# A change to a kernel

A Trainium2 kernel in Tile for eight cores. Each change is traced through the code before it is run; then its result is given, and at the end why.

## The inputs

From the reference program:

~~~python
kernel_name = 'mk_adaln_ffn_d2_seqx_r8_6ee376'
~~~

The reference program's inputs, by name, type and shape, before any split over the cores:

~~~text
x: bfloat16 [32, 128, 128]
fside_BxS_0: bfloat16 [32, 128]
cond_1024: bfloat16 [32, 128]
L0_cond_coeffs: bfloat16 [3, 3, 3]
L0_ffn_Wg: bfloat16 [128, 8]
L0_ffn_bg: bfloat16 [8]
L0_ffn_W1: bfloat16 [8, 128, 256]
L0_ffn_b1: bfloat16 [8, 256]
L0_ffn_W2: bfloat16 [8, 256, 128]
L0_ffn_b2: bfloat16 [8, 128]
L1_cond_Wx: bfloat16 [128, 128]
L1_cond_Wh: bfloat16 [128, 128]
L1_cond_b: bfloat16 [128]
L1_ffn_ln_scale: bfloat16 [128]
L1_ffn_ln_bias: bfloat16 [128]
L1_ffn_gate_w: bfloat16 [8, 128]
L1_ffn_Wg: bfloat16 [8, 128, 256]
L1_ffn_Wu: bfloat16 [8, 128, 256]
L1_ffn_Wd: bfloat16 [8, 256, 128]
L1_ffn_sWg: bfloat16 [128, 256]
L1_ffn_sWu: bfloat16 [128, 256]
L1_ffn_sWd: bfloat16 [256, 128]
~~~

## The kernel

This version passes the check below.

~~~python
import numpy as np
import ml_dtypes
from concourse import mybir
F32 = mybir.dt.float32
BF = mybir.dt.bfloat16
FP16 = mybir.dt.float16
AF = mybir.ActivationFunctionType
OP = mybir.AluOpType
AX = mybir.AxisListType
E = 8
D = 128
NB = 32
W = 2 * NB
FIRST = 3
SWEEPS = 7
def input_shard_spec():
    b = ("core_a", "core_b", "hbm")
    return {
        "x": (b, None, None),
        "fside_BxS_0": (b, None),
        "cond_1024": (b, None),
    }
def _bc(ap, n):
    return ap.unsqueeze(len(ap.shape)).to_broadcast(list(ap.shape) + [n])
def _top2_gates(nc, pool, pre, lg, inv_t, eps, gt):
    v = nc.vector
    t3 = lambda n: pool.tile([128, 2, E], F32, name=pre + n)
    t2 = lambda n: pool.tile([128, 2], F32, name=pre + n)
    z, s2, rd = t2("z"), t2("s2"), t2("rd")
    mx, d, th, sel, den, ex, es = (t3(n) for n in "mx d th sel den ex es".split())
    for r in range(2):
        v.max(out=mx[:, r, :], in_=lg[:, r, :])
    yield
    v.tensor_tensor(d[:], lg, _bc(mx[:, :, 0], E), OP.subtract)
    nc.scalar.activation(th[:], d[:], AF.Tanh, scale=0.5 * inv_t)
    yield
    v.tensor_tensor(sel[:], lg, _bc(mx[:, :, 1], E), OP.is_ge)
    yield
    v.tensor_scalar(den[:], th[:], -1.0, 1.0, OP.mult, OP.add)
    yield
    v.reciprocal(den[:], den[:])
    yield
    v.scalar_tensor_tensor(ex[:], th[:], 1.0, den[:], OP.add, OP.mult)
    yield
    v.tensor_tensor(es[:], ex[:], sel[:], OP.mult)
    yield
    v.tensor_reduce(z[:], ex[:], AX.X, OP.add)
    v.tensor_reduce(s2[:], es[:], AX.X, OP.add)
    yield
    v.scalar_tensor_tensor(rd[:], z[:], float(eps), s2[:], OP.mult, OP.add)
    yield
    v.reciprocal(rd[:], rd[:])
    yield
    v.tensor_tensor(gt, es[:], _bc(rd[:], E), OP.mult)
    yield
def kernel(tc, ins, outs):
    nc = tc.nc
    out = outs[0]
    v, s, pe, g = nc.vector, nc.scalar, nc.tensor, nc.gpsimd
    const_np = np.zeros((128, 140), np.float32)
    const_np[:, :128] = np.eye(128)
    for n in range(4):
        for a in range(3):
            for b in range(3):
                r = n * 9 + a * 3 + b
                const_np[r, 128:132] = (a >= 1, a == 0, a == 2, a != 2)
                const_np[r, 132:136] = (b >= 1, b == 0, b == 2, b != 2)
                const_np[r, 136 + n] = 1
    const_d = nc.inline_tensor(const_np.astype(ml_dtypes.bfloat16), "constbf")
    with tc.sbuf_pool(name="const", bufs=1) as cp, tc.sbuf_pool(name="work", bufs=1) as wp, \
            tc.sbuf_pool(name="rot", bufs=3) as rp, tc.psum_pool(name="ps", bufs=1) as pp:
        def A(shape=(128, 512), dt=F32, name="pA"):
            return pp.tile(list(shape), dt, name=name, tag="A", bufs=5)
        f, c = ins["fside_BxS_0"], ins["cond_1024"]
        FC = [cp.tile([36, 128], BF, name=f"FC{i}") for i in range(2)]
        nc.sync.dma_start(out=FC[1][:], in_=c[:, :].unsqueeze(1).to_broadcast([4, 9, 128]))
        CT = cp.tile([128, 140], BF, name="CT")
        nc.scalar.dma_start(out=CT[:], in_=const_d[:])
        nc.sync.dma_start(out=FC[0][:], in_=f[:, :].unsqueeze(1).to_broadcast([4, 9, 128]))
        I = CT[:, 0:128]
        mk = CT[0:36, 128:140]
        cf = cp.tile([36, 3], BF, name="cf")
        nc.gpsimd.dma_start(
            out=cf[:], in_=ins["L0_cond_coeffs"][:, :, :].rearrange("a b c -> (a b) c").unsqueeze(0).to_broadcast([4, 9, 3])
        )
        X = []
        for h in range(2):
            xt = cp.tile([128, 2, D], BF, name=f"X{h}")
            nc.scalar.dma_start(
                out=xt[:], in_=ins["x"][2 * h:2 * h + 2, :, :].flatten().rearrange("(p r d) -> p r d", p=128, r=2)
            )
            X.append(xt)
        s.preload_act_table(AF.Gelu)
        W1 = cp.tile([128, E, 256], BF, name="W1")
        W2 = cp.tile([128, E, 2, D], BF, name="W2")
        w1v = ins["L0_ffn_W1"][:, :, :].rearrange("e d h -> d e h")
        w2v = ins["L0_ffn_W2"][:, :, :].rearrange("e (p c) d -> p e c d", c=2)
        b1r = cp.tile([8, 256], BF, name="b1r")
        b2r = cp.tile([8, D], BF, name="b2r")
        nc.sync.dma_start(out=b1r[:], in_=ins["L0_ffn_b1"][:, :])
        nc.sync.dma_start(out=W1[:, 0:4, :], in_=w1v[:, 0:4, :])
        nc.sync.dma_start(out=W2[:, 0:4], in_=w2v[:, 0:4])
        nc.sync.dma_start(out=W1[:, 4:8, :], in_=w1v[:, 4:8, :])
        nc.sync.dma_start(out=W2[:, 4:8], in_=w2v[:, 4:8])
        nc.sync.dma_start(out=b2r[:], in_=ins["L0_ffn_b2"][:, :])
        Wg0 = cp.tile([128, E], BF, name="Wg0")
        nc.gpsimd.dma_start(out=Wg0[:], in_=ins["L0_ffn_Wg"][:, :])
        dz = cp.tile([128, 512], BF, name="dz")
        v.memset(dz[:], 0.0)
        bgp = cp.tile([128, 2, E], BF, name="bgp")
        v.memset(bgp[:], 0.0)
        nc.gpsimd.dma_start(out=bgp[0:1, :, :], in_=ins["L0_ffn_bg"][:].unsqueeze(0).to_broadcast([2, E]).unsqueeze(0))
        Wx = cp.tile([128, 128], BF, name="Wx")
        Wh = cp.tile([128, 128], BF, name="Wh")
        nc.sync.dma_start(out=Wx[:], in_=ins["L1_cond_Wx"][:, :])
        nc.sync.dma_start(out=Wh[:], in_=ins["L1_cond_Wh"][:, :])
        bpad = cp.tile([128, 128], BF, name="bpad")
        v.memset(bpad[:], 0.0)
        nc.gpsimd.dma_start(out=bpad[0:1, :], in_=ins["L1_cond_b"][:].unsqueeze(0))
        hc4 = cp.tile([4, 128], BF, name="hc4")
        nc.gpsimd.dma_start(out=hc4[:], in_=c[:, :])
        Wg = cp.tile([128, 9, 256], BF, name="Wg")
        Wu = cp.tile([128, 9, 256], BF, name="Wu")
        Wd = cp.tile([128, 9, 2, D], BF, name="Wd")
        gwr = cp.tile([8, 128], BF, name="gwr")
        nc.gpsimd.dma_start(out=gwr[:], in_=ins["L1_ffn_gate_w"][:, :])
        lnr = cp.tile([2, 128], BF, name="lnr")
        nc.gpsimd.dma_start(out=lnr[0:1, :], in_=ins["L1_ffn_ln_scale"][:].unsqueeze(0))
        nc.gpsimd.dma_start(out=lnr[1:2, :], in_=ins["L1_ffn_ln_bias"][:].unsqueeze(0))
        nc.gpsimd.dma_start(out=Wg[:, 8, :], in_=ins["L1_ffn_sWg"][:, :])
        nc.gpsimd.dma_start(out=Wu[:, 8, :], in_=ins["L1_ffn_sWu"][:, :])
        nc.gpsimd.dma_start(out=Wd[:, 8], in_=ins["L1_ffn_sWd"][:, :].rearrange("(p c) d -> p c d", c=2))
        nc.gpsimd.dma_start(out=Wg[:, 0:8, :], in_=ins["L1_ffn_Wg"][:, :, :].rearrange("e d h -> d e h"))
        nc.gpsimd.dma_start(out=Wu[:, 0:8, :], in_=ins["L1_ffn_Wu"][:, :, :].rearrange("e d h -> d e h"))
        nc.gpsimd.dma_start(out=Wd[:, 0:8], in_=ins["L1_ffn_Wd"][:, :, :].rearrange("e (p c) d -> p e c d", c=2))
        e0 = cp.tile([128, 128], BF, name="e0")
        v.memset(e0[:], 0.0)
        v.memset(e0[0:1, :], 1.0)
        ones16 = cp.tile([128, 256], BF, name="ones16")
        v.memset(ones16[:], 1.0)
        one1 = cp.tile([128, 1], FP16, name="one1")
        v.memset(one1[:], 1.0)
        mh = cp.tile([128, 2], F32, name="mh")
        g.memset(mh[:], -0.5)
        m128 = cp.tile([128, 128], F32, name="m128")
        g.memset(m128[:], 1.0 / 128)
        F36 = cp.tile([36, 3, 128], BF, name="F36")
        G36 = cp.tile([36, 2, 256], BF, name="G36")
        b1T = cp.tile([128, 2, 8], F32, name="b1T")
        h0T = cp.tile([128, 4], FP16, name="h0T")
        class Half:
            pass
        a, b = Half(), Half()
        for h, z in enumerate((a, b)):
            z.h = h
            z.xT = cp.tile([128, 256], BF, name=f"xT{h}")
            z.dW = cp.tile([128, 256], BF, name=f"dW{h}")
            z.gt0 = cp.tile([128, 2, E], F32, name=f"gtA{h}")
            z.gt1 = cp.tile([128, 2, E], F32, name=f"gtB{h}")
            z.yT = cp.tile([128, 256], BF, name=f"yT{h}")
            z.xp = cp.tile([128, 256], FP16, name=f"xp{h}")
            z.H = cp.tile([128, 256], FP16, name=f"H{h}")
            z.ends = [cp.tile([128, 2, NB + 1], FP16, name=f"end{h}{i}") for i in range(2)]
            z.mine = cp.tile([128, 2, D], BF, name=f"mine{h}")
            z.pend = []
        y1 = [wp.tile([36, 128], BF, name=f"y1{i}") for i in range(2)]
        y2 = [wp.tile([36, 128], BF, name=f"y2{i}") for i in range(2)]
        def warm(n):
            wz = A(name="wz")
            for _ in range(n):
                pe.matmul(wz[:], dz[:, 0:128], dz[:], start=True, stop=True)
        def powers():
            for i in (1, 0):
                v.tensor_scalar(y1[i][:], FC[i][:], mk[:, 4 * i:4 * i + 1], mk[:, 4 * i + 1:4 * i + 2], OP.mult, OP.add)
                v.tensor_scalar(y2[i][:], FC[i][:], mk[:, 4 * i + 2:4 * i + 3], mk[:, 4 * i + 3:4 * i + 4], OP.mult, OP.add)
                if i == 1:
                    gtab(0)
                    gtab(1)
            for i in (2, 1, 0):
                v.scalar_tensor_tensor(F36[:, i, :], y1[0][:], cf[:, i:i + 1], y2[0][:], OP.mult, OP.mult)
        def gtab(n):
            gv = G36[:, n // 2].rearrange("p (c n q) -> p n c q", c=2, n=2)[:, n % 2]
            v.scalar_tensor_tensor(gv, y1[1][:].rearrange("p (q c) -> p c q", c=2), mk[:, 8 + n:9 + n],
                                   y2[1][:].rearrange("p (q c) -> p c q", c=2), OP.mult, OP.mult)
        def transp(z):
            wps = A((128, 256), BF, name="wps")
            for r in range(2):
                pe.transpose(wps[:, r * 128:(r + 1) * 128], X[z.h][:, r, :], I)
            s.copy(z.xT[:], wps[:])
        def cond(z):
            h = z.h
            P01 = A((128, 2, 256), name="P01")
            P2 = A((128, 256), name="P2")
            for i in (2, 1, 0):
                pe.matmul(P2[:] if i == 2 else P01[:, i, :], F36[:, i, :], G36[:, h, :], start=True, stop=True)
            yield
            ta = wp.tile([128, 256], F32, name=f"ta{h}")
            v.tensor_tensor(ta[:], z.xT[:], P2[:], OP.mult)
            yield
            v.tensor_tensor(ta[:], ta[:], P01[:, 1, :], OP.add)
            yield
            v.tensor_tensor(ta[:], ta[:], z.xT[:], OP.mult)
            yield
            v.tensor_tensor(z.dW[:], ta[:], P01[:, 0, :], OP.add)
            yield
        def router0(z):
            h = z.h
            lp = A((128, 2, E), name="lp")
            pe.matmul(lp[:].rearrange("p r e -> p (r e)"), e0[:], bgp[:].rearrange("p r e -> p (r e)"), start=True,
                      stop=False, skip_group_check=True)
            for r in range(2):
                pe.matmul(lp[:, r, :], z.dW[:, r * 128:(r + 1) * 128], Wg0[:], start=False, stop=r == 1,
                          skip_group_check=True)
            lg = wp.tile([128, 2, E], F32, name=f"lg{h}")
            v.tensor_copy(lg[:], lp[:])
            yield
            yield from _top2_gates(nc, wp, f"a{h}", lg[:], 1.0 / 5.0, 1e-9, z.gt0[:])
            z.gb = wp.tile([128, 2, E], BF, name=f"gb0{h}")
            v.tensor_copy(z.gb[:], z.gt0[:])
            yield
        def gates_t(z):
            gTp = A((8, 256), name="gTp")
            for r in range(2):
                pe.matmul(gTp[:, r * 128:(r + 1) * 128], z.gb[:, r, :], I, start=True, stop=True)
            z.gT = wp.tile([8, 256], BF, name=f"gT{z.h}")
            v.tensor_copy(z.gT[:], gTp[:])
        def up0(z, e):
            z.u = A((128, 2, 256), name="u")
            z.hh = rp.tile([128, 2, 256], BF, name="h0", tag="h0")
            for cc in range(2):
                pe.matmul(z.u[:, cc, :], W1[:, e, cc::2], z.dW[:], start=True, stop=True)
        def gelu0(z, e, cc):
            s.activation(z.hh[:, cc, :], z.u[:, cc, :], AF.Gelu, bias=b1T[:, cc, e:e + 1])
        def down0(z, e, hh):
            if e % 2 == 0:
                z.oe = A((128, 2, 2, D), name="oe")
            for r in range(2):
                for cc in range(2):
                    pe.matmul(z.oe[:, e % 2, r, :], hh[:, cc, r * 128:(r + 1) * 128], W2[:, e, cc, :],
                              start=cc == 0, stop=cc == 1)
        def prod0(z, e):
            z.pr = rp.tile([128, 2, 2, D], BF, name="pr", tag="pr")
            gv_ = z.gt0[:, :, e:e + 2].rearrange("p r e -> p e r")
            v.tensor_tensor(z.pr[:], z.oe[:], _bc(gv_, D), OP.mult)
        def accum0(z, pr, e):
            for k in range(2):
                for r in range(2):
                    pe.matmul(z.yp[:, r * 128:(r + 1) * 128], pr[:, k, r, :], I, start=e + k + r == 0, stop=False,
                              skip_group_check=True)
        def experts0(z):
            prev = None
            pend = None
            for e in range(E + 1):
                if e == 0:
                    z.yp = pp.tile([128, 256], F32, name="yp", tag="acc", bufs=1)
                if e < E:
                    up0(z, e)
                    hh = z.hh
                    gelu0(z, e, 0)
                    yield
                    gelu0(z, e, 1)
                if e:
                    down0(z, e - 1, prev)
                    if e == 6:
                        gates_t(z)
                    if e % 2 == 0:
                        if pend is not None:
                            accum0(z, pend, e - 4)
                        prod0(z, e - 2)
                        pend = z.pr
                prev = hh
                yield
            pe.matmul(z.yp[:], b2r[:], z.gT[:], start=False, stop=False, skip_group_check=True)
            xp = A((128, 256), name="xp")
            pe.matmul(xp[:], Wx[:], z.xT[:], start=True, stop=False)
            pe.matmul(xp[:], bpad[:], ones16[:], start=False, stop=False)
            accum0(z, pend, 6)
            v.tensor_copy(z.yT[:], z.yp[:])
            yield
            pe.matmul(xp[:], Wx[:], z.yT[:], start=False, stop=True)
            v.tensor_scalar(z.xp[:], xp[:], 60000.0, -60000.0, OP.min, OP.max)
            yield
        def cls(ap, k):
            return ap.rearrange("p (c n q ch) -> p c ch n q", c=2, n=2, ch=2)[:, k % 2, k // 2]
        def rnn(z):
            for i in range(2):
                g.tensor_copy(z.ends[i][:, :, 0:1], h0T[:, 2 * z.h:2 * z.h + 2].unsqueeze(2))
            prev = None
            for w in range(SWEEPS):
                ps = pp.tile([128, 8, 2, NB], F32, name="step", tag="r", bufs=2)
                k0 = FIRST if w == 0 else 0
                xv = z.xp[:].rearrange("p (c n q ch) -> p ch c n q", c=2, n=2, ch=2)
                for ch in range(k0 // 2, 2):
                    kk = max(k0, 2 * ch)
                    pe.matmul(ps[:, kk:2 * ch + 2], I, xv[:, ch, kk - 2 * ch:], start=ch == k0 // 2, stop=False,
                              skip_group_check=True)
                if w:
                    prev = z.ends[(w + 1) % 2][:, :, 0:NB]
                for k in range(k0, 4):
                    if prev is not None:
                        pe.matmul(ps[:, k], Wh[:], prev, start=False, stop=True, skip_group_check=True)
                    if w == SWEEPS - 1:
                        dst = cls(z.H[:], k)
                    elif k == 3:
                        dst = z.ends[w % 2][:, :, 1:1 + NB]
                    else:
                        st = rp.tile([128, 2, NB], FP16, name="st", tag=f"st{z.h}")
                        dst = st[:]
                    s.activation(dst, ps[:, k], AF.Tanh)
                    prev = dst
                    yield
        def consts1():
            gwp = A((128, 8), name="gwp")
            pe.matmul(gwp[:], gwr[:], I[0:8, 0:8], start=True, stop=True)
            lnp = A((128, 2), name="lnp")
            pe.matmul(lnp[:], lnr[:], I[0:2, 0:2], start=True, stop=True)
            gw = cp.tile([128, 8], F32, name="gw")
            v.tensor_copy(gw[:], gwp[:])
            ln = cp.tile([128, 2], F32, name="ln")
            v.tensor_copy(ln[:], lnp[:])
            gs = cp.tile([128, 8], F32, name="gs")
            v.tensor_scalar(gs[:], gw[:], ln[:, 0:1], None, OP.mult)
            lnb = cp.tile([128, 128], F32, name="lnb")
            v.tensor_copy(lnb[:], ln[:, 1:2].to_broadcast([128, 128]))
            yield
            mean_p = A((128, 8), name="mean_p")
            pe.matmul(mean_p[:], m128[:], gs[:], start=True, stop=True)
            cb_p = A((128, 8), name="cb_p")
            pe.matmul(cb_p[:], lnb[:], gw[:], start=True, stop=True)
            gc = cp.tile([128, 8], F32, name="gc")
            v.tensor_tensor(gc[:], gs[:], mean_p[:], OP.subtract)
            v.tensor_copy(Rt[:, 0:8], gc[:])
            v.tensor_tensor(Rt[:, 9:17], gc[:], Rt[:, 0:8], OP.subtract)
            v.memset(Rt[:, 8:9], 1.0)
            v.tensor_copy(cb[:], cb_p[:])
            yield
        Rt = cp.tile([128, 17], BF, name="Rt")
        cb = cp.tile([128, 8], F32, name="cb")
        def router1(z):
            h = z.h
            hsq = wp.tile([128, 256], FP16, name=f"hsq{h}")
            v.tensor_tensor(hsq[:], z.H[:], z.H[:], OP.mult)
            rl = A((128, 2, 10), name="rl")
            for r in range(2):
                cs = slice(r * 128, (r + 1) * 128)
                pe.matmul(rl[:, r, 0:9], z.H[:, cs], Rt[:, 0:9], start=r == 0, stop=False, skip_group_check=True)
                pe.matmul(rl[:, r, 0:8], z.H[:, cs], Rt[:, 9:17], start=False, stop=False, skip_group_check=True)
                pe.matmul(rl[:, r, 9:10], hsq[:, cs], one1[:], start=False, stop=r == 1, skip_group_check=True)
            yield
            rs = wp.tile([128, 2, 10], F32, name=f"rs{h}")
            v.tensor_copy(rs[:], rl[:])
            mu2 = wp.tile([128, 2], F32, name=f"mu2{h}")
            v.scalar_tensor_tensor(mu2[:], rs[:, :, 8], -1.0 / 16384, rs[:, :, 8], OP.mult, OP.mult)
            var = wp.tile([128, 2], F32, name=f"var{h}")
            v.scalar_tensor_tensor(var[:], rs[:, :, 9], 1.0 / 128, mu2[:], OP.mult, OP.add)
            v.tensor_scalar(var[:], var[:], 0.0, 1e-5, OP.max, OP.add)
            rstd = wp.tile([128, 2], F32, name=f"rstd{h}")
            g.tensor_tensor(rstd[:], var[:], mh[:], OP.pow)
            yield
            lg = wp.tile([128, 2, E], F32, name=f"lgb{h}")
            v.tensor_tensor(lg[:], rs[:, :, 0:8], _bc(rstd[:], E), OP.mult)
            v.tensor_tensor(lg[:], lg[:], cb[:].unsqueeze(1).to_broadcast([128, 2, E]), OP.add)
            yield
            yield from _top2_gates(nc, wp, f"b{h}", lg[:], 1.0, 1e-5, z.gt1[:])
        ORDER = [8] + list(range(8))
        def gu1(z, e):
            z.gp, z.up = A((128, 2, 256), name="gp"), A((128, 2, 256), name="up")
            for cc in range(2):
                pe.matmul(z.gp[:, cc, :], Wg[:, e, cc::2], z.H[:], start=True, stop=True)
            for cc in range(2):
                pe.matmul(z.up[:, cc, :], Wu[:, e, cc::2], z.H[:], start=True, stop=True)
        def experts1(z, rt):
            nxt = lambda n: [next(rt, None) for _ in range(n)]
            accf = z.acc[:].rearrange("p r d -> p (r d)")
            oe, pend, ts = None, None, {}
            def accum(pend, last):
                for k in range(2):
                    pe.matmul(accf, I, pend[:, k].rearrange("p r d -> p (r d)"), start=False, stop=last and k == 1,
                              skip_group_check=True)
            for i in range(len(ORDER) + 1):
                if i < len(ORDER):
                    e = ORDER[i]
                    gp, up = z.gp, z.up
                    sg = rp.tile([128, 2, 256], BF, name="sg", tag="sg")
                    ts[i] = rp.tile([128, 2, 256], BF, name="t1", tag="t1")
                    s.activation(sg[:], gp[:], AF.Silu)
                    if i + 1 < len(ORDER):
                        gu1(z, ORDER[i + 1])
                    nxt((1, 1, 3, 3)[i] if i < 4 else 0)
                    yield
                    v.tensor_tensor(ts[i][:], sg[:], up[:], OP.mult)
                    nxt((1, 1, 3, 9)[i] if i < 4 else 0)
                if i:
                    e, t = ORDER[i - 1], ts.pop(i - 1)
                    if e == 8:
                        for r in range(2):
                            for cc in range(2):
                                pe.matmul(z.acc[:, r, :], t[:, cc, r * 128:(r + 1) * 128], Wd[:, e, cc, :],
                                          start=False, stop=False, skip_group_check=True)
                    else:
                        if e % 2 == 0:
                            oe = A((128, 2, 2, D), name="oe1")
                        for r in range(2):
                            for cc in range(2):
                                pe.matmul(oe[:, e % 2, r, :], t[:, cc, r * 128:(r + 1) * 128], Wd[:, e, cc, :],
                                          start=cc == 0, stop=cc == 1)
                        if e % 2 == 1:
                            if pend is not None:
                                accum(pend, False)
                            pend = rp.tile([128, 2, 2, D], BF, name="pr1", tag="pr")
                            gv_ = z.gt1[:, :, e - 1:e + 1].rearrange("p r e -> p e r")
                            v.tensor_tensor(pend[:], oe[:], _bc(gv_, D), OP.mult)
                    yield
            accum(pend, True)
            v.tensor_tensor(z.mine[:], z.acc[:], X[z.h][:], OP.add)
            yield
        def start1(z, rt):
            z.acc = pp.tile([128, 2, D], F32, name="acc", tag="acc", bufs=1)
            gu1(z, 8)
            next(rt)
            for r in range(2):
                pe.matmul(z.acc[:, r, :], z.yT[:, r * 128:(r + 1) * 128], I, start=r == 0, stop=False, skip_group_check=True)
        def ship(z):
            h = z.h
            every = cp.tile([128, 8, 256], BF, name=f"every{h}")
            with tc.collective(replica_groups=[list(range(8))], shared_outs=[every[:]], sems=1) as cc_:
                (recv,) = cc_.sems
                cc_.remote_dma_broadcast_einops(every[:], z.mine[:].rearrange("p r d -> p (r d)"), remote_sem=recv,
                                                repeat="R p f -> S p R f")
                cc_.wait_inc(recv, 16, acquire=[every[:]])
            ov = out[:, :, :].rearrange("(R h n) t d -> h R (n t d)", R=8, h=2)[h].rearrange("R (p f) -> p R f", p=128)
            nc.sync.dma_start(out=ov, in_=every[:])
        def step(gen, n=1):
            ok = True
            for _ in range(n):
                ok = next(gen, 0) is None
            return ok
        def drain(*gens):
            gens = list(gens)
            while gens:
                gens = [q for q in gens if step(q)]
        ET = mybir.EngineType
        with tc.manual_schedule(engines={ET.PE, ET.Activation, ET.DVE}):
            warm(8)
            b1p = A((128, 2, 8), name="b1p")
            transp(a)
            for cc in range(2):
                pe.matmul(b1p[:, cc, :], b1r[:, cc::2], I[0:8, 0:8], start=True, stop=True)
            transp(b)
            warm(2)
            powers()
            drain(cond(a))
            v.tensor_copy(b1T[:], b1p[:])
            l0a, l0b = experts0(a), experts0(b)
            rt = router0(a)
            step(l0a, 1)
            step(rt, 1)
            step(l0a, 2)
            step(rt, 4)
            gtab(2)
            step(rt, 1)
            gtab(3)
            cb_ = cond(b)
            step(cb_)
            step(l0a, 1)
            while step(rt):
                step(cb_)
            step(l0a, 2)
            drain(cb_)
            step(l0a, 4)
            h0p = A((128, 4), name="h0p")
            pe.matmul(h0p[:], hc4[:], I[0:4, 0:4], start=True, stop=True)
            v.tensor_scalar(h0T[:], h0p[:], 60000.0, -60000.0, OP.min, OP.max)
            rtb = router0(b)
            step(l0a, 7)
            step(l0b, 1)
            step(l0a, 1)
            step(l0b, 1)
            step(rtb, 1)
            drain(l0a)
            step(l0b, 1)
            ra, rb = rnn(a), rnn(b)
            while step(ra):
                step(rtb, 4)
                if not step(l0b):
                    break
            cs = consts1()
            while step(ra):
                step(rb)
                step(cs)
            rt = router1(a)
            start1(a, rt)
            l1a = experts1(a, rt)
            live = True
            while step(l1a):
                if live:
                    live = step(rb)
            drain(rb)
            ship(a)
            rt = router1(b)
            start1(b, rt)
            drain(experts1(b, rt))
            ship(b)
~~~

## The check

Each version is built for the chip and then run in the instruction-level simulator with its race detector on. The run must end, and the outputs must be finite and agree with the reference within bounds. A version can fail by a data race, a semaphore race, a deadlock, NaN or inf, wrong values, a read of memory that it has not written, or a refusal by the build. The simulator fills memory that was never written with NaN and refuses most reads of bytes that still belong to an earlier tile. Tile gives a tile its slot at its first write; tiles of one tag take their slots in the order in which the code first writes them, while other ready work may be reordered; a deadlock over slots is found when the kernel is built. The race detector takes semaphore waits and drains, with what follows from them, as order. Queue order serves between TensorE's matmuls and transposes, except in the row-tile case below; on another engine it does not order a compute instruction's write after an earlier compute instruction's read, whatever the distance. It also counts as data races, when nothing orders them, two engines on one PSUM bank and 32-partition quadrant, reads included; two matmuls from different row tiles of one tiling mode into one bank and quadrant; and two Pool instructions in which different Q7 cores both read or both write the same 16 partitions, the cores being counted from each operand's start partition. A wait on an engine's compute instruction covers its earlier compute instructions. Most reads of SBUF or PSUM bytes last written under another tensor's name are refused, padding included.

## Change 1, to the kernel above

~~~diff
--- before.py
+++ after.py
@@ -71,6 +71,7 @@
             tc.sbuf_pool(name="rot", bufs=3) as rp, tc.psum_pool(name="ps", bufs=1) as pp:
         def A(shape=(128, 512), dt=F32, name="pA"):
             return pp.tile(list(shape), dt, name=name, tag="A", bufs=5)
+        s.preload_act_table(AF.Gelu)
         f, c = ins["fside_BxS_0"], ins["cond_1024"]
         FC = [cp.tile([36, 128], BF, name=f"FC{i}") for i in range(2)]
         nc.sync.dma_start(out=FC[1][:], in_=c[:, :].unsqueeze(1).to_broadcast([4, 9, 128]))
@@ -90,7 +91,6 @@
                 out=xt[:], in_=ins["x"][2 * h:2 * h + 2, :, :].flatten().rearrange("(p r d) -> p r d", p=128, r=2)
             )
             X.append(xt)
-        s.preload_act_table(AF.Gelu)
         W1 = cp.tile([128, E, 256], BF, name="W1")
         W2 = cp.tile([128, E, 2, D], BF, name="W2")
         w1v = ins["L0_ffn_W1"][:, :, :].rearrange("e d h -> d e h")
@@ -170,12 +170,14 @@
             for _ in range(n):
                 pe.matmul(wz[:], dz[:, 0:128], dz[:], start=True, stop=True)
         def powers():
-            for i in (1, 0):
-                v.tensor_scalar(y1[i][:], FC[i][:], mk[:, 4 * i:4 * i + 1], mk[:, 4 * i + 1:4 * i + 2], OP.mult, OP.add)
-                v.tensor_scalar(y2[i][:], FC[i][:], mk[:, 4 * i + 2:4 * i + 3], mk[:, 4 * i + 3:4 * i + 4], OP.mult, OP.add)
-                if i == 1:
-                    gtab(0)
-                    gtab(1)
+            mf = wp.tile([36, 12], F32, name="mf")
+            v.tensor_copy(mf[:], mk)
+            s.activation(y1[0][:], FC[0][:], AF.Identity, scale=mf[:, 0:1], bias=mf[:, 1:2])
+            s.activation(y2[0][:], FC[0][:], AF.Identity, scale=mf[:, 2:3], bias=mf[:, 3:4])
+            v.tensor_scalar(y1[1][:], FC[1][:], mf[:, 4:5], mf[:, 5:6], OP.mult, OP.add)
+            v.tensor_scalar(y2[1][:], FC[1][:], mf[:, 6:7], mf[:, 7:8], OP.mult, OP.add)
+            gtab(0)
+            gtab(1)
             for i in (2, 1, 0):
                 v.scalar_tensor_tensor(F36[:, i, :], y1[0][:], cf[:, i:i + 1], y2[0][:], OP.mult, OP.mult)
         def gtab(n):
@@ -189,8 +191,8 @@
             s.copy(z.xT[:], wps[:])
         def cond(z):
             h = z.h
-            P01 = A((128, 2, 256), name="P01")
-            P2 = A((128, 256), name="P2")
+            P01 = pp.tile([128, 2, 256], F32, name="P01", tag="r", bufs=2)
+            P2 = A((128, 256), name="P2") if h == 0 else pp.tile([128, 512], F32, name="P2", tag="r", bufs=2)[:, 0:256]
             for i in (2, 1, 0):
                 pe.matmul(P2[:] if i == 2 else P01[:, i, :], F36[:, i, :], G36[:, h, :], start=True, stop=True)
             yield
@@ -362,7 +364,7 @@
             v.tensor_tensor(lg[:], lg[:], cb[:].unsqueeze(1).to_broadcast([128, 2, E]), OP.add)
             yield
             yield from _top2_gates(nc, wp, f"b{h}", lg[:], 1.0, 1e-5, z.gt1[:])
-        ORDER = [8] + list(range(8))
+        ORDERS = [[8] + list(range(8)), list(range(8)) + [8]]
         def gu1(z, e):
             z.gp, z.up = A((128, 2, 256), name="gp"), A((128, 2, 256), name="up")
             for cc in range(2):
@@ -373,6 +375,7 @@
             nxt = lambda n: [next(rt, None) for _ in range(n)]
             accf = z.acc[:].rearrange("p r d -> p (r d)")
             oe, pend, ts = None, None, {}
+            ORDER = ORDERS[z.h]
             def accum(pend, last):
                 for k in range(2):
                     pe.matmul(accf, I, pend[:, k].rearrange("p r d -> p (r d)"), start=False, stop=last and k == 1,
@@ -393,13 +396,17 @@
                 if i:
                     e, t = ORDER[i - 1], ts.pop(i - 1)
                     if e == 8:
+                        if pend is not None:
+                            accum(pend, False)
+                            pend = None
                         for r in range(2):
                             for cc in range(2):
                                 pe.matmul(z.acc[:, r, :], t[:, cc, r * 128:(r + 1) * 128], Wd[:, e, cc, :],
-                                          start=False, stop=False, skip_group_check=True)
+                                          start=False, stop=i == len(ORDER) and r + cc == 2, skip_group_check=True)
                     else:
                         if e % 2 == 0:
-                            oe = A((128, 2, 2, D), name="oe1")
+                            oe = A((128, 2, 2, D), name="oe1") if z.h == 0 else \
+                                pp.tile([128, 2, 2, D], F32, name="oe1", tag="r", bufs=2)
                         for r in range(2):
                             for cc in range(2):
                                 pe.matmul(oe[:, e % 2, r, :], t[:, cc, r * 128:(r + 1) * 128], Wd[:, e, cc, :],
@@ -411,12 +418,13 @@
                             gv_ = z.gt1[:, :, e - 1:e + 1].rearrange("p r e -> p e r")
                             v.tensor_tensor(pend[:], oe[:], _bc(gv_, D), OP.mult)
                     yield
-            accum(pend, True)
+            if pend is not None:
+                accum(pend, True)
             v.tensor_tensor(z.mine[:], z.acc[:], X[z.h][:], OP.add)
             yield
         def start1(z, rt):
             z.acc = pp.tile([128, 2, D], F32, name="acc", tag="acc", bufs=1)
-            gu1(z, 8)
+            gu1(z, ORDERS[z.h][0])
             next(rt)
             for r in range(2):
                 pe.matmul(z.acc[:, r, :], z.yT[:, r * 128:(r + 1) * 128], I, start=r == 0, stop=False, skip_group_check=True)
@@ -441,27 +449,30 @@
                 gens = [q for q in gens if step(q)]
         ET = mybir.EngineType
         with tc.manual_schedule(engines={ET.PE, ET.Activation, ET.DVE}):
-            warm(8)
+            warm(9)
             b1p = A((128, 2, 8), name="b1p")
             transp(a)
             for cc in range(2):
                 pe.matmul(b1p[:, cc, :], b1r[:, cc::2], I[0:8, 0:8], start=True, stop=True)
             transp(b)
-            warm(2)
             powers()
-            drain(cond(a))
+            gtab(2)
+            ca = cond(a)
+            step(ca)
+            cb_ = cond(b)
+            step(ca, 1)
+            gtab(3)
+            drain(ca)
             v.tensor_copy(b1T[:], b1p[:])
             l0a, l0b = experts0(a), experts0(b)
             rt = router0(a)
             step(l0a, 1)
             step(rt, 1)
             step(l0a, 2)
-            step(rt, 4)
-            gtab(2)
-            step(rt, 1)
-            gtab(3)
-            cb_ = cond(b)
             step(cb_)
+            step(rt, 2)
+            step(cb_, 1)
+            step(rt, 2)
             step(l0a, 1)
             while step(rt):
                 step(cb_)
~~~

### Trace

1. Hunks in order.
   - `s.preload_act_table(AF.Gelu)` moves to the head of the kernel; no buffer.
   - `powers`: new SBUF tile `mf` [36,12] F32. `y1[0]`, `y2[0]` move to the Scalar engine, `y1[1]`, `y2[1]` take fp32 scalars, and the gtab(0), gtab(1) calls follow.
   - `cond`: P01 goes to PSUM tag "r". P2 stays in "A" for h=0 and goes to "r" for h=1.
   - `ORDERS`: half b takes experts 0..7 and then 8; half a keeps 8 first.
   - `experts1`: picks `ORDERS[z.h]`. The e==8 branch flushes `pend` and may carry the stop flag. `oe1` for b goes to "r". The tail accum is conditional.
   - `start1`: `gu1(z, ORDERS[z.h][0])`.
   - Main sequence: warm(9), warm(2) removed, gtab(2), gtab(3) and the cond(b) steps moved earlier.

2. Table preload. Does anything need it after the DMAs? It takes no tile as operand. Identity is one of the cheap functions that the Trainium skill's ScalarE page says appear in every table set, so `AF.Identity` finds its entry beside Gelu.

3. `powers` operands. `v.tensor_copy(mf[:], mk)` writes all 36x12 values before any use. Columns 0 to 3 feed the two activations as [36,1] fp32 scale and bias, which the engine accepts as per-partition pointers. Columns 4 to 7 feed `tensor_scalar`, where both pointers are F32, so they share a dtype. Are the values unchanged? Column 0 is (a>=1) and column 1 is (a==0), so y1[0] is f or 1, as before; i=0 used mk columns 0:4 and i=1 used 4:8. The F36 writes on Vector read the Scalar engine's output of y1[0] and y2[0]; that is a cross-engine dependence on tiles, which Tile waits for. `gtab` still reads `mk[:, 8+n]` from CT as bf16, its only pointer scalar.

4. Tag "r" in `cond`. Sizes: P01 is 2x256 fp32 = 2 KiB, P2 as [128,512] is 2 KiB, `step` is 8x2x32 fp32 = 2 KiB, and oe1 is 2x2x128 fp32 = 2 KiB. Banks: A 5, acc 1, r 2, total 8. First writes in "r": P01a takes one slot. In cond(b), i=2 comes first, so P2b takes the other. P01b then needs P01a's slot, whose last reader is `v.tensor_tensor(z.dW[:], ta[:], P01[:, 0, :], OP.add)` of half a. `drain(ca)` issues that before the first `step(cb_)`, so no cycle forms. `drain(cb_)` finishes P2b and P01b before either `rnn` opens a `step` tile.

5. Early tables for cond. cond(a) reads G36[:,0], written by gtab(0) and gtab(1) inside `powers`. cond(b) reads G36[:,1]: gtab(2) precedes `step(ca)`, gtab(3) precedes `drain(ca)`, and creating `cb_ = cond(b)` runs no body. Its first `step(cb_)` comes later, so both halves are written.

6. Tag "A" near the start: wz, wps(a), b1p, wps(b), P2a make five. The next, u for expert 0, can take wz's slot, which only earlier warm matmuls touched. lp follows once the Scalar copy has read wps(a). The readers are all issued earlier, and half b's P01 and P2 no longer compete.

7. `router0(a)` in the new main order: 1 + 2 + 2 steps, then `while step(rt)` runs it out. l0a has then had four steps, ending with down0 of expert 0. The first `prod0` comes at e=2, so gt0 of half a is written before it.

8. Accumulation for b. At i=9, e is 8: `accum(pend, False)` flushes experts 6 and 7, then four matmuls run, and stop is set when i==9 and r+cc==2, the last one. `pend` is None, so the tail accum is skipped. For a at i=1, `pend` is None and i is not 9, so the flow is as before. The group's start flag stays on the first identity matmul in `start1`, before any Wd product.

9. The gates for half b. The new order brings the first gated product forward; is gt1 written by then? The producer is the last stage of `_top2_gates`, `v.tensor_tensor(gt, es[:], _bc(rd[:], E), OP.mult)`, reached through `rt`. Count of `next` calls needed: router1 has three yields of its own (the rl matmuls, rstd, lg). Then come max 4, d and th 5, sel 6, den 7, reciprocal 8, ex 9, es 10, z and s2 11, rd 12, reciprocal 13, gt 14. The write is issued in the 14th call.

10. Calls made, by `(1, 1, 3, 3)` before each yield and `(1, 1, 3, 9)` after the product:
   - `start1`: 1.
   - i=0: 2, then 3.
   - i=1: 4, then 5.
   - i=2: 8, then 11.
   - i=3: 14, then up to 23.

   `rt` of half b is stepped nowhere else: after `start1(b, rt)` the only call is `drain(experts1(b, rt))`.

11. The consumer for a: ORDER[2] = 1, so expert 1 is handled at i=3, after 23 calls; gt1 is ready. For b: ORDER = 0,1,..., so expert 1 is `ORDER[i - 1]` at i=2. There e%2==1 leads to `gv_ = z.gt1[:, :, e - 1:e + 1]` and `v.tensor_tensor(pend[:], oe[:], _bc(gv_, D), OP.mult)`, with only 11 calls made. The last stage issued is z and s2. The tile `gtB1` of half b has no writer yet.

12. Could something else have filled or ordered it? `z.gt1` is allocated per half under its own name (`gtB0`, `gtB1`). Half a's router wrote gtB0. No memset touches gtB1. Both the product and the later gt write are on Vector, in a manually scheduled engine, and dependences follow program order, so the later write counts as write-after-read and cannot move ahead. The product of experts 0 and 1 therefore reads a tile that was never written.

13. The remaining place: oe1 for b in "r". rb is drained before `ship(a)`, so both slots are free; each oe1 is released by its product. No cycle appears.

14. Weighing. The riskier-looking bank moves close at `drain(ca)` and `drain(cb_)`. The read of `gtB1` at i=2, three router steps too early, is certain on every schedule. The forecast is a read of never-written memory; the next likeliest form is NaN from that fill, or a refusal when the unwritten tile is met during the build.

Verdict before the run: it reads memory that it has not written, or goes out of bounds (chance of passing: 4 in 100).

### Result

The version read memory that it had not written, or went out of bounds.

~~~text
concourse.bass_interp.WorkerFailure: Worker process crashed during simulation: 1 (exit code 1), 2 (exit code 1), 3 (exit code 1), 4 (exit code 1), 7 (exit code 1)
Worker 1 raised RuntimeError: Attempt to read data for sbuf tensor gtB1_187 (id: 50) accessed memory that's uninitialized
(The other workers' errors are in this exception's `raised`, and on stderr.)
~~~

## Trying a fix

Steps 9 to 12 found it: worker 1's `gtB1_187` (id: 50) is half b's `z.gt1`, read at i=2 after 11 router calls, while the 14th writes it. Three more calls in the i=2 entry, before that product, supply the write and keep the new order.

~~~diff
--- before.py
+++ after.py
@@ -393,5 +393,5 @@
                     yield
                     v.tensor_tensor(ts[i][:], sg[:], up[:], OP.mult)
-                    nxt((1, 1, 3, 9)[i] if i < 4 else 0)
+                    nxt((1, 1, 6, 9)[i] if i < 4 else 0)
                 if i:
                     e, t = ORDER[i - 1], ts.pop(i - 1)
~~~

The count becomes 1, 3, 5, 8 and then 14 at i=2, exactly the call that writes `gt1`, ahead of half b's first gated product. The moved stages are Vector work on SBUF and open no PSUM tile; their one Tanh stays in call 5. Half a gets its gates earlier, and surplus `next` calls return None. What remains is a fault that the uninitialised read hid, such as a race or a wrong value in half b's tail. Chance of passing: 88 in 100.

The patched version passed the check.

The pass confirms that three more calls at i=2 put the `gt1` write before half b's first gated product; the patched version was not run on a chip. This cures the fault and keeps all of the change. The shared tuple also moves half a's router stages ahead of its i=2 Wd matmuls in program order, which half a did not need. Delaying half b's first product to i=3 is another place to mend.

## Why change 1 failed

The deciding rule is that a tile that a Vector instruction reads must be written in program order before that read; it comes from the code and the message. Before the change `[8] + list(range(8))` protected these lines for both halves: expert 1 came at i=3, after the 14th call. `ORDERS[1]` took away that one iteration.

A chip would be harmed too: by the code's order, experts 0 and 1 of half b would be scaled by whatever bytes lay in that SBUF (not run).

The trace in hindsight. The forecast was right. Steps 9 to 11 decided it, and their counts hold on recount. The message settles step 12's question whether anything else fills the tile. The pass of the patched version, which keeps the moved "r" tiles and the early `cond` steps, supports steps 4 to 8 and 13 in the simulator.

To carry over. When a change reorders the work of a loop that also advances a generator by a fixed schedule of `next` calls, count the calls made before each first read of what the generator writes.
